# A change to a kernel

A Trainium2 kernel in raw Bass. Each change is traced through the code before it is run; then its result is given, and at the end why.

## The inputs

From the reference program:

~~~python
kernel_name = 'mk_xattn_ffn_d1_seqx_r4_b8bc81'
~~~

The reference program's inputs, by name, type and shape:

~~~text
x: float32 [8, 112, 1024]
ctx_4096: float32 [8, 375, 1024]
L0_xattn_Wq: float32 [1024, 4096]
L0_xattn_Wk: float32 [1024, 512]
L0_xattn_Wv: float32 [1024, 512]
L0_xattn_Wo: float32 [4096, 1024]
L0_ffn_gate_w: float32 [1024, 8]
L0_ffn_up_w: float32 [1024, 2048]
L0_ffn_down_w: float32 [2048, 1024]
L0_ffn_fc1_w: float32 [1024, 512]
L0_ffn_fc2_w: float32 [512, 1024]
L0_ffn_expert_w: float32 [512, 512]
L0_ffn_ln_gamma: float32 [1024]
L0_ffn_ln_beta: float32 [1024]
~~~

## The kernel

This version passes the check below. Parts that the changes do not touch are left out, as marked.

~~~python
from contextlib import ExitStack
import concourse.bass as bass
from concourse import mybir
F32 = mybir.dt.float32
F32R = mybir.dt.float32r
ALU = mybir.AluOpType
ACT = mybir.ActivationFunctionType
AX = mybir.AxisListType
P = 128
B, SQ, HID = 8, 112, 1024
SC = 375
NH, NKV, D = 32, 4, 128
G = NH // NKV
INT, LAT, NE = 2048, 512, 8
KEYS = SC + SQ
KP = 488
KT = KP // 4
# ... lines 18 to 30 stand in the diff
T_WO = T_Q + NH
T_FC1 = T_WO + NKV * NK
# ... lines 33 to 36 left out
EDGE = 4
SLAB_AT = (2 * list(range(EDGE)) + list(range(EDGE, NH - EDGE)) + 2 * list(range(NH - EDGE, NH))
           + list(range(T_WO, T_FC1)) + list(range(T_FC1 - NK, T_FC1))
           + 2 * list(range(T_FC1, T_EXP)) + list(range(T_EXP, N_SLABS)) + list(range(N_SLABS - NK, N_SLABS)))
P_Q2 = 2 * EDGE
# ... lines 42 to 55 left out
SEG1 = [g for r in range(4) for g in both("ln", r)] + weave(
    [("q", h * EDGE + m, m, h) for h in range(2) for m in range(EDGE)], {j: both("ln", 4 + j) for j in range(3)})
SEG_Q3 = [("q", P_Q3 + h * EDGE + m, NH - EDGE + m, h) for h in range(2) for m in range(EDGE)]
# ... lines 59 to 82 left out
C_SEG1 = 0
C_Q2 = C_SEG1 + len(SEG1)
C_Q3 = C_Q2 + 2 * (NH - 2 * EDGE)
C_KV = C_Q3 + len(SEG_Q3)
# ... lines 87 to 96 left out
H_SEG1 = hi_before(SEG1, 0)
H_Q2 = H_SEG1[-1]
H_Q3 = hi_before(SEG_Q3, H_Q2 + 2 * (NH - 2 * EDGE))
H_KV = H_Q3[-1]
H_SEG2 = hi_before(SEG2, H_KV + 8 * B)
H_FFN = H_SEG2[-1]
L_FFN = 2 * (LAT // P)
def xattn_ffn(nc, x, ctxT, slabs, wkv, gate, gamma, beta, out):
    with ExitStack() as top:
        def sb(name, cols, dt=F32):
            return top.enter_context(nc.sbuf_tensor(name, [P, cols], dt))
        def sem(name):
            return top.enter_context(nc.semaphore(name))
        def sems(name, n):
            return [sem(f"{name}{j}") for j in range(n)]
# ... lines 112 to 122 stand in the diff
        RC = sb("slab_split", 4 * SLAB, F32R)
        RD = sb("small_region", 2048, F32R)
        RAW = sb("slab_raw", 2 * SLAB)
        FB = sb("tile_region", 4096)
        YR = sb("y_region", NK * ROWS)
# ... lines 128 to 131 left out
        def part(t, at, n):
            return t[:, at:at + n]
        def f32(ap):
            return ap.bitcast(F32)
        def rows_hl(region, tiles):
            views, at_ = [], 0
            for first, end in PARTS:
                n = tiles * (end - first)
# ... lines 140 to 149 stand in the diff
        at = 0
        QB = [part(RB, at + s * 2 * QC, 2 * QC) for s in range(2)]
        at += 4 * QC
        KB = [part(RB, at + s * 2 * KP, 2 * KP) for s in range(2)]
        at += 4 * KP
        VB = [part(RB, at + s * 8 * D, 8 * D) for s in range(2)]
        assert at + 16 * D <= 8 * PIECE
# ... lines 157 to 165 stand in the diff
        CRAW = part(FB, 0, NK * SC).rearrange("p (k n) -> p k n", k=NK)
        PR = [part(FB, i * KP, KP) for i in range(QT)]
        XIN = [part(FB, s * HID, HID) for s in range(2)]
        XN = part(FB, 2 * HID, HID)
        BETA = part(FB, 3 * HID, HID)
        RWREP = part(FB, 0, ROWS).rearrange("p (r n) -> p r n", r=RT)
        RWB = part(FB, HID, ROWS)
        LGT = part(FB, 2 * HID, ROWS)
        RELU = part(FB, 3 * HID, 512)
        SQT = part(FB, 3 * HID + 512, 512)
        GAMMA = part(FB, 0, HID)
# ... lines 177 to 182 stand in the diff
        mv = small[:, 16:16 + 2 * RT].rearrange("p (r c) -> p r c", c=2)
        sd = small[:, 32:32 + RT]
# ... lines 185 to 197 left out
        LAST_USE.append([j for j in range(4) if order[j] is bank[5]][0])
# ... lines 199 to 201 left out
        def gb(c):
            return GB[c % 4]
        s_x = sems("x_loaded", RT)
        s_raw = sems("slab_loaded", 2)
        s_piece = sems("kv_piece_loaded", 2)
        s_ctx = sem("ctx_loaded")
# ... lines 208 to 214 stand in the diff
        s_x2st = sems("x2_stored", 2)
        s_misc = sem("gate_beta_loaded")
        s_gamma = sem("gamma_loaded")
        s_out = sems("out_stored", 2)
# ... lines 219 to 223 left out
        s_mm = sem("group_done")
        s_hi = sem("hi_of_group")
        s_ev = sem("group_taken")
        s_lo = sem("lo_of_tile")
        s_relu = sem("relu_done")
        s_whi = sem("slab_hi")
# ... lines 230 to 232 left out
        s_chi = sem("ctx_hi")
# ... lines 234 to 245 left out
        s_avl = sem("av_lo")
        s_zero = sem("y_zeroed")
# ... lines 248 to 252 left out
        s_o = sem("out_tile")
        top.enter_context(nc.allow_non_contiguous_dma(reason="scratch rows of 448 bytes"))
# ... lines 255 to 261 stand in the diff
            def load_slab(p, s, slab):
                sp.wait_ge(s_wlo, p - 1)
# ... lines 264 to 267 left out
            def next_slabs(p0, n):
                assert SLAB_AT[p0 + 2:p0 + n + 2] == list(range(SLAB_AT[p0 + 2], SLAB_AT[p0 + 2] + n))
                with sp.Fori(0, n // 2) as i:
                    for s in range(2):
                        load_slab(p0 + 2 + 2 * i + s, s, SLAB_AT[p0 + 2] + 2 * i + s)
            for r in range(RT):
                sp.dma_start(X7[:, r, :], x[r * P:(r + 1) * P, :]).then_inc(s_x[r], 16)
                if r in (3, 5):
                    s = (r - 3) // 2
# ... lines 277 to 300 stand in the diff
                    q_position(m + EDGE, g % 2, kv, g, C_Q2 + 2 * (m - EDGE))
            q_heads(0, EDGE, G - EDGE)
            with sp.Fori(1, NKV - 1) as kv:
                q_heads(kv, 0, G)
            sp.wait_ge(s_plo, NK)
            sp.dma_start(CRAW, ctxT[0]).then_inc(s_ctx, 16)
            q_heads(NKV - 1, 0, EDGE - 2)
# ... lines 308 to 315 stand in the diff
            next_slab(P_Q3)
            for p in range(P_Q3, P_WO):
                if p + 1 < P_WO:
                    next_slab(p + 1)
                if p == P_Q3 + EDGE:
# ... lines 321 to 334 stand in the diff
                    latents(b + 1, 1 - j)
                    sp.wait_ge(s_clo, b + 1)
# ... lines 337 to 351 stand in the diff
                        load_qk(0, u // 4, u // 4, u // 4)
                    if not more and u == 7:
                        for n in range(2):
                            load_v(n, n)
            with sp.Fori(0, B // 2 - 1) as i:
# ... lines 357 to 387 stand in the diff
            for s in range(2):
                sp.dma_start(XIN[s], x[s * P:(s + 1) * P, :]).then_inc(s_xin[s], 16)
            turns = slab_turns(SEG2)
            next_slab(P_SEG2)
            for j, g in enumerate(SEG2):
# ... lines 393 to 432 left out
        def _(pool):
            pool.memset(ident[:, :], 0.0).then_inc(s_const, 1)
            pool.memset(ones[:, :], 1.0).then_inc(s_const, 1)
# ... lines 436 to 442 stand in the diff
                pool.tensor_tensor(WS[s][1], RAWS[s], f32(WS[s][0]), ALU.subtract).then_inc(s_wlo, 1)
            def slabs_lo(p0, n):
                with pool.Fori(0, n // 2) as i:
                    for j in range(2):
                        slab_lo(p0 + 2 * i + j, 1 - j)
            def zero_pad(j):
                for l in range(2):
                    pool.memset(f32(HT[j][l][:, :, KEYS:KP]), 0.0).then_inc(s_pad, 1)
            def ctx_lo(b, j):
                pool.wait_ge(s_chi, b + 1)
                pool.tensor_tensor(HT[j][1][:, :, 0:SC], CRAW, f32(HT[j][0][:, :, 0:SC]),
                                   ALU.subtract).then_inc(s_clo, 1)
            slab_lo(0, 0)
            slabs_lo(1, P_Q3 + EDGE)
            slab_lo(P_Q3 + EDGE + 1, 1)
            pool.wait_ge(s_mm, C_Q3 + EDGE)
            pool.wait_ge(s_xt, XT_STORED)
            zero_pad(0)
            for p in range(P_Q3 + EDGE + 2, P_WO + 1):
                slab_lo(p, p % 2)
            pool.wait_ge(s_mm, C_KV)
            zero_pad(1)
            ctx_lo(1, 1)
# ... lines 466 to 473 stand in the diff
                for i in range(QT):
                    pool.wait_ge(s_rec, QT * n + i + 1)
                    pool.tensor_tensor(PR[i], PR[i], rrow[:, i:i + 1].broadcast_to([P, KP]),
# ... lines 477 to 484 stand in the diff
                slabs_lo(P_WO + 1 + kv * NK, NK)
            with pool.Fori(0, B - 1) as i:
                p_normalise((NKV - 1) * B + i + 1)
# ... lines 488 to 490 left out
            for j, g in enumerate(SEG2):
# ... lines 492 to 500 left out
        def _(act):
            def slab_hi(p, s, c):
                act.wait_ge(s_raw[s], 8 * p + 16 - 8 * s)
                act.wait_ge(s_mm, c)
                act.activation(WS[s][0], RAWS[s], ACT.Copy).then_inc(s_whi, 1)
            def next_hi(p0, n, c0):
                with act.Fori(0, n // 2) as i:
                    for s in range(2):
                        slab_hi(p0 + 1 + 2 * i + s, 1 - s, c0 + 4 * i + 2 * s)
            def hi(c, dst, src, scale=1.0):
                act.wait_ge(s_mm, c + 1)
                act.activation(dst, src, ACT.Copy, scale=scale).then_inc(s_hi, 1)
            def sqrt_var(r, n):
                act.wait_ge(s_agg, n + 1)
# ... lines 515 to 524 stand in the diff
            for r in range(2):
                sqrt_var(r, r)
            for j, g in enumerate(SEG1):
                c = C_SEG1 + j
                if g[0] == "ln":
# ... lines 530 to 532 left out
                    rows_hi(XT, r, h, c)
                    if (r, h) == (3, 1):
                        sqrt_var(4, 4)
                    if r == 1 and h == 1:
                        slab_hi(0, 0, c)
                else:
# ... lines 539 to 561 stand in the diff
            act.wait_ge(s_ev, C_Q2)
            with act.Fori(0, NK // 2 - 1) as i:
                for j in range(2):
# ... lines 565 to 572 stand in the diff
                act.activation(HT[j][0][:, :, 0:SC], CRAW, ACT.Copy).then_inc(s_chi, 1)
            for j, g in enumerate(SEG_Q3):
                _, p, m, h = g
                c = C_Q3 + j
                slab_hi(p + 1, (p + 1) % 2, c)
# ... lines 578 to 601 stand in the diff
                               accum_out=rowsum[:, i:i + 1]).then_inc(s_exp, 1)
            def attention(n, b, scores, av):
                for i in range(QT):
                    if av:
                        act.wait_ge(s_t, QT * (n - 1) + i + 1)
                        act.activation(PT[0][0:KT, :, i * P:(i + 1) * P],
                                       TB[RING[i]][0:KT, :].rearrange("p (t n) -> p t n", t=4),
                                       ACT.Copy).then_inc(s_pth, 1)
                    if scores and i >= 1:
                        exp(n, i - 1)
                if scores:
                    exp(n, QT - 1)
                if av:
                    for a in range(2):
# ... lines 616 to 622 stand in the diff
                    attention(kv * B + b + 1, b, True, True)
                next_hi(P_WO + kv * NK, NK, C_WO + kv * 2 * NK)
            with act.Fori(0, B - 1) as b:
                attention((NKV - 1) * B + b + 1, b, True, True)
            attention(NKV * B, B - 1, False, True)
# ... lines 628 to 634 left out
            for j, g in enumerate(SEG2):
# ... lines 636 to 643 left out
                if what == "exp":
                    n = PARTS[g[3]][1] - PARTS[g[3]][0]
                    act.wait_ge(s_ev, c + 1)
# ... lines 647 to 649 left out
            def up(p0, c0):
                with act.Fori(0, NK // 2) as i:
                    for s in range(2):
                        m = 2 * i + s
                        slab_hi(p0 + 1 + m, 1 - s, c0 + 2 * m)
                        for h, (first, end) in enumerate(PARTS):
                            c, n = c0 + 2 * m + h, end - first
                            act.wait_ge(s_mm, c + 1)
                            act.activation(RELU[:, 0:n], gb(C_FFN + 2 * s + h)[:, 0:n], ACT.Relu).then_inc(s_relu, 1)
                            act.wait_ge(s_ev, c + 1)
# ... lines 660 to 665 left out
            for j, g in enumerate(SEG3):
                if j in turns and turns[j] + 1 < N_POS:
                    slab_hi(turns[j] + 1, (turns[j] + 1) % 2, C_SEG3 + j + 1)
# ... lines 669 to 671 left out
        def _(dve):
# ... lines 673 to 676 left out
                dve.wait_ge(s_link, chain[0])
            def lo(c, h, dst, src, hi_of):
                dve.wait_ge(s_hi, h + 1)
                dve.tensor_tensor(dst, src, f32(hi_of), ALU.subtract).then_inc(s_ev, 1)
            def rows_lo(xt, r, h, c, nh):
                lo(c, nh, row_tile(xt, 1, r, h), gb(c)[:, :].rearrange("p (k n) -> p k n", k=4), row_tile(xt, 0, r, h))
            def mean_var(r, n, halves):
                for h in range(2):
                    ins = dve.bn_stats(stats[:, 6 * h:6 * h + 6], halves[h])
                link(ins)
# ... lines 687 to 691 left out
            def normalise(r, n, dst, src):
# ... lines 693 to 703 stand in the diff
            for r in range(2):
                x_stats(r)
            normalise(0, 0, X7[:, 0, :], X7[:, 0, :])
            for j, g in enumerate(SEG1):
                c = C_SEG1 + j
                if g[0] == "ln":
# ... lines 710 to 714 left out
                    rows_lo(XT, r, h, c, H_SEG1[j])
                    if (r, h) == (3, 1):
                        x_stats(4)
# ... lines 718 to 747 stand in the diff
            def max_of(n, i):
                dve.wait_ge(s_s, QT * n + i + 1)
                dve.reduce_max(negmax[:, i:i + 1], SB[RING[i]][:, 0:KEYS], AX.X, negate=True).then_inc(s_max, 1)
            def av_lo(n, b, a):
                dve.wait_ge(s_avh, 2 * n + a + 1)
                at_ = (slice(None), slice(4 * a, 4 * a + 4), bass.ds(b * SQ, SQ))
                dve.tensor_tensor(AT[1][at_], AV[a][:, 0:QH].rearrange("p (g n) -> p g n", g=4),
                                  f32(AT[0][at_]), ALU.subtract).then_inc(s_avl, 1)
            def attention(n, b, scores, av, pending=True):
                for i in range(QT):
                    if scores and i < QT - 1:
                        max_of(n, i)
                    if av and pending and i == QT - 1:
                        av_lo(n - 2, b - 1, 1)
                    if av:
                        dve.wait_ge(s_pth, QT * (n - 1) + i + 1)
                        cols = slice(i * P, (i + 1) * P)
                        dve.tensor_tensor(PT[1][0:KT, :, cols], TB[RING[i]][0:KT, :].rearrange("p (t n) -> p t n", t=4),
                                          f32(PT[0][0:KT, :, cols]), ALU.subtract).then_inc(s_ptl, 1)
                    if scores and i == 6:
                        reciprocal_sums(n, 0, 4)
                if scores:
                    max_of(n, QT - 1)
                    reciprocal_sums(n, 4, QT)
                if av:
                    av_lo(n - 1, b, 0)
            def add_to_y(c, c_static, m, h):
                dve.wait_ge(s_mm, c + 1)
                cols = slice(*PARTS[h])
                dve.tensor_tensor(Y[:, m, cols], Y[:, m, cols], gb(c_static)[:, 0:PARTS[h][1] - PARTS[h][0]],
                                  ALU.add).then_inc(s_ev, 1)
            def y_slabs(c0, c_static):
                with dve.Fori(0, NK // 2) as i:
# ... lines 781 to 788 stand in the diff
                    attention(kv * B + b + 1, b, True, True)
                av_lo(kv * B + B - 1, B - 1, 1)
                y_slabs(C_WO + kv * 2 * NK, C_WO)
            attention((NKV - 1) * B + 1, 0, True, True, False)
            with dve.Fori(1, B - 1) as b:
                attention((NKV - 1) * B + b + 1, b, True, True)
            attention(NKV * B, B - 1, False, True)
            av_lo(NKV * B - 1, B - 1, 1)
            dve.wait_ge(s_phi, 9)
            dve.tensor_tensor(GT[1][:, :, 0:NE], gate_raw[:, :].rearrange("p (k e) -> p k e", k=NK),
                              f32(GT[0][:, :, 0:NE]), ALU.subtract).then_inc(s_gs, 1)
            def x2_tile(c, r, h):
# ... lines 801 to 804 left out
                dve.tensor_tensor(XIN[r % 2][:, cols], XIN[r % 2][:, cols], gb(c)[:, :], ALU.add).then_inc(s_ev, 1)
                if h == 1:
                    dve.wait_ge(s_ev, c + 1)
                    mean_var(r, RT + r, [XIN[r % 2][:, 0:512], XIN[r % 2][:, 512:1024]])
                    normalise(r, RT + r, XN, XIN[r % 2])
            def routing_weights(c):
                dve.tensor_copy(lg, gb(c)[:, 0:RT * NE]).then_inc(s_ev, 1)
                dve.wait_ge(s_ev, c + 1)
# ... lines 813 to 819 left out
                for r in range(RT):
                    dve.tensor_scalar(RWREP[:, r, :], ones[:, :], rw[:, r:r + 1], None, ALU.mult).then_inc(s_rw, 1)
            n_lo = 0
            for j, g in enumerate(SEG2):
# ... lines 824 to 834 left out
                elif what == "logit":
                    dve.wait_ge(s_mm, c + 1)
                    dve.tensor_copy(LGT[0:NE, cols], gb(c)[0:NE, 0:n]).then_inc(s_ev, 1)
# ... lines 838 to 840 left out
                elif what == "routing":
                    cols = slice(*PARTS[g[1]])
                    dve.wait_ge(s_mm, c + 1)
                    dve.tensor_copy(RWB[:, cols], gb(c)[:, 0:cols.stop - cols.start]).then_inc(s_ev, 1)
                elif what == "exp":
                    dve.wait_ge(s_mm, c + 1)
                    dve.wait_ge(s_ev, c)
                    if n_lo:
                        dve.wait_ge(s_lo, n_lo)
                    dve.tensor_tensor(SQT[:, 0:n], gb(c)[:, 0:n], RWB[:, cols], ALU.mult).then_inc(s_ev, 1)
                    dve.wait_ge(s_hi, H_SEG2[j] + 1)
                    dve.tensor_tensor(IN[h][1][:, 4 + g[2], :], SQT[:, 0:n], f32(IN[h][0][:, 4 + g[2], :]),
                                      ALU.subtract).then_inc(s_lo, 1)
                    n_lo += 1
                elif what == "fc2":
                    dve.wait_ge(s_mm, c + 1)
                    dve.tensor_copy(Y[:, g[2], cols], gb(c)[:, 0:n]).then_inc(s_ev, 1)
            def up(f):
                with dve.Fori(0, NK // 2) as i:
                    for s in range(2):
                        for h, (first, end) in enumerate(PARTS):
# ... lines 862 to 864 left out
                            dve.scalar_tensor_tensor(out=SQT[:, 0:w], in0=gb(C_FFN + 2 * s + h)[:, 0:w], scalar=0.0,
                                                     in1=RELU[:, 0:w], op0=ALU.max, op1=ALU.mult).then_inc(s_ev, 1)
                            dve.wait_ge(s_hi, H_FFN + n + 1)
                            dve.tensor_tensor(IN[h][1][:, 2 * i + s, :], SQT[:, 0:w], f32(IN[h][0][:, 2 * i + s, :]),
                                              ALU.subtract).then_inc(s_lo, 1)
# ... lines 870 to 876 left out
            def z_out(c, r):
# ... lines 878 to 881 left out
                for h in range(2):
                    cols = slice(512 * h, 512 * h + 512)
                    dve.scalar_tensor_tensor(out=CEN[s][:, cols], in0=gb(c + h)[:, :], scalar=mv[:, r, 0:1],
                                             in1=GAMMA[:, cols], op0=ALU.subtract, op1=ALU.mult).then_inc(s_ev, 1)
                dve.wait_ge(s_ev, c + 2)
                dve.wait_ge(s_xin[s], 16 * ((RT + 1 - s) // 2 + r // 2 + 1))
                dve.scalar_tensor_tensor(out=CEN[s], in0=CEN[s], scalar=rs[:, r:r + 1], in1=XB[r],
                                         op0=ALU.mult, op1=ALU.add).then_inc(s_o, 1)
# ... lines 890 to 901 left out
        def _(pe):
            def bank_free(c):
                pe.wait_ge(s_ev, c - 3)
            def three(out_ap, w, a, first, last):
                pe.matmul(out_ap, w[0], a[0], start=first, stop=False)
                pe.matmul(out_ap, w[0], a[1], start=False, stop=False)
# ... lines 908 to 918 stand in the diff
                return AT[l][:, k, PARTS[h][0]:PARTS[h][1]]
# ... lines 920 to 924 left out
            def transposes(c, src):
                if c >= 4:
                    bank_free(c)
                for k in range(4):
                    last = pe.transpose(gb(c)[:, k * P:(k + 1) * P], src(k), ident[:, :])
                last.then_inc(s_mm, 1)
            pe.wait_ge(s_const, 3)
            for j, g in enumerate(SEG1):
                c = C_SEG1 + j
# ... lines 934 to 938 left out
                else:
                    _, p, m, h = g
# ... lines 941 to 955 stand in the diff
            with pe.Fori(0, B // 2) as i:
                for j in range(2):
# ... lines 958 to 961 left out
                    for u in range(8):
                        bank_free(C_KV + 8 * b + u)
                        dst = gb(C_KV + u)
# ... lines 965 to 978 left out
            def attention(n, s, loads, scores, with_av, ev):
                for i in range(QT):
                    if with_av:
                        pe.wait_ge(s_pn, QT * (n - 1) + i + 1)
                        if i < 3 and ev is not None:
                            pe.wait_ge(s_ev, ev - 3 + LAST_USE[i])
                        if i >= 3:
                            pe.wait_ge(s_ptl, QT * (n - 1) + FREED_BY[i])
                        for t in range(4):
                            last = pe.transpose(TB[RING[i]][0:KT, t * P:(t + 1) * P], PR[i][:, t * KT:(t + 1) * KT],
                                                ident[:, :])
                        last.then_inc(s_t, 1)
                    if scores:
                        if i == 0:
                            pe.wait_ge(s_qk[s], loads)
                        if i >= 3 or with_av:
                            pe.wait_ge(s_exp, QT * n + FREED_BY[i])
                        three(SB[RING[i]][:, 0:KP], [QB[s][:, l * QC + i * P:l * QC + (i + 1) * P] for l in range(2)],
                              [KB[s][:, l * KP:(l + 1) * KP] for l in range(2)], True, True).then_inc(s_s, 1)
                    if with_av:
                        if i == 3:
                            pe.wait_ge(s_v[1 - s], loads_of_v(n, s))
                            pe.wait_ge(s_avl, 1 + 2 * (n - 1))
                            if ev is not None:
                                pe.wait_ge(s_ev, ev - 3 + LAST_USE[3])
                        if i == 5:
                            pe.wait_ge(s_ptl, QT * (n - 1) + 4)
                            av(1 - s, 0, [0, 1])
                        if i == 6:
                            av(1 - s, 0, [2, 3]).then_inc(s_av, 1)
                        if i == 6:
                            pe.wait_ge(s_avl, 2 * n)
                            pe.wait_ge(s_ptl, QT * n)
                            av(1 - s, 1, range(4)).then_inc(s_av, 1)
# ... lines 1013 to 1020 stand in the diff
                        n = kv * B + 2 * i + j + 1
                        attention(n, 1 - j, loads_of_qk(n, 1 - j), True, True,
                                  C_WO + kv * 2 * NK if j == 0 else None)
                with pe.Fori(0, NK // 2) as i:
                    for s in range(2):
                        m = 2 * i + s
                        pe.wait_ge(s_wlo, P_WO + kv * NK + m + 1)
                        for h in range(2):
                            pe.wait_ge(s_avl, 2 + 2 * B * kv + (10, 2 * B)[h])
                            product(s, of_attention, h, 0, G, 0, C_WO + kv * 2 * NK + 2 * m + h, C_WO + 2 * s + h)
# ... lines 1031 to 1038 left out
            for j, g in enumerate(SEG2):
# ... lines 1040 to 1042 left out
                if what == "wo":
                    pe.wait_ge(s_avl, 2 + 2 * B * (NKV - 1) + (10 if j == 0 else 2 * B))
                    product(g[1] % 2, of_attention, g[3], 0, G, 0, c, c)
                elif what == "y":
                    if g[2] == 0:
                        pe.wait_ge(s_ev, ev_of["wo", int(g[1] >= 4)])
# ... lines 1049 to 1053 left out
                elif what == "fc1":
                    pe.wait_ge(s_ev, ev_of["n", g[3]])
                    product(g[1] % 2, of_parts(X2), g[3], 0, NK, 0, c, c)
                elif what == "logit":
                    pe.wait_ge(s_gs, 1)
                    pe.wait_ge(s_ev, ev_of["n", g[3]])
# ... lines 1060 to 1064 left out
                elif what == "logitT":
                    bank_free(c)
                    pe.wait_ge(s_ev, ev_of["logit", 1])
# ... lines 1068 to 1078 left out
                elif what == "exp":
                    pe.wait_ge(s_ev, ev_of["fc1", g[3]])
# ... lines 1081 to 1100 left out
            for j, g in enumerate(SEG3):
# ... lines 1102 to 1107 left out
                else:
                    if g[2] == 0:
                        pe.wait_ge(s_ev, ev_of["down", int(g[1] >= 4)])
# ... lines 1111 to 1144 left out
~~~

## The check

Each version is built for the chip and then run in the instruction-level simulator with its race detector on. The run must end, and the outputs must be finite and agree with the reference within bounds. A version can fail by a data race, a semaphore race, a deadlock, NaN or inf, wrong values, a read of memory that it has not written, or a refusal by the build. The simulator fills memory that was never written with NaN and refuses most reads of bytes that still belong to an earlier tile.

## Change 1, to the kernel above

~~~diff
--- before.py
+++ after.py
@@ -18,13 +18,15 @@
 ROWS = B * SQ
 RT = ROWS // P
 PARTS = ((0, 4 * P), (4 * P, ROWS))
+HALF = ROWS // 2
 NK = HID // P
 QC = G * SQ
 QT = QC // P
 QH = QC // 2
 SLAB = NK * P
 SCALE = float(D) ** -0.5
-XT_STORED = 16 * NK * 4
+XT_STORED = 16 * NK
+PAIRS = NH // 2
 FREE = 16
 EPS = 1e-5
 T_Q = 0
@@ -112,11 +114,11 @@
         def dram(name, shape):
             return nc.dram_tensor(name, shape, F32).ap()
         xt_d = dram("xt_scratch", (P, 2, NK, ROWS))
-        q_d = dram("q_scratch", (NKV, P, 2, G, ROWS))
+        q_d = dram("q_scratch", (NKV, P, B, 2, QC))
         k_d = dram("k_scratch", (NKV, B, P, 2 * KP))
-        v_d = dram("v_scratch", (NKV, B, KT, 2, 4, D))
+        v_d = dram("v_scratch", (NKV, B, P, 8 * D))
         k_f = k_d.rearrange("h b p c -> (h b) p c")
-        v_f = v_d.rearrange("h b p l t d -> (h b) p (l t d)")
+        v_f = v_d.rearrange("h b p c -> (h b) p c")
         x2_d = dram("x2_beta_scratch", (ROWS, HID))
         RA = sb("act_region", 2 * 2 * NK * KP, F32R)
         RB = sb("mid_region", 16384, F32R)
@@ -140,10 +142,11 @@
                 views.append([part(region, at_ + l * n, n).rearrange("p (k n) -> p k n", k=tiles) for l in range(2)])
                 at_ += 2 * n
             return views
-        XT = rows_hl(RA, NK)
+        XTA = part(RA, 0, 2 * NK * ROWS).rearrange("p (l k n) -> p l k n", l=2, k=NK)
+        XT = [XTA[:, l] for l in range(2)]
         AT = [part(RA, l * NK * ROWS, NK * ROWS).rearrange("p (g n) -> p g n", g=G) for l in range(2)]
-        HT = [[part(RA, (2 * j + l) * NK * KP, NK * KP).rearrange("p (k n) -> p k n", k=NK)
-               for l in range(2)] for j in range(2)]
+        HTA = [part(RA, 2 * j * NK * KP, 2 * NK * KP).rearrange("p (l k n) -> p l k n", l=2, k=NK) for j in range(2)]
+        HT = [[HTA[j][:, l] for l in range(2)] for j in range(2)]
         IN = rows_hl(RA, NK)
         PIECE = 2 * 512
         WKV = [[part(RB, (2 * j + l) * PIECE, PIECE) for l in range(2)] for j in range(8)]
@@ -157,9 +160,8 @@
         PT = [part(RB, 8 * PIECE + l * 4 * QC, 4 * QC).rearrange("p (t n) -> p t n", t=4) for l in range(2)]
         X2 = rows_hl(RB, NK)
         WS = [[part(RC, (2 * s + l) * SLAB, SLAB) for l in range(2)] for s in range(2)]
-        KVST = [[part(RD, (2 * s + l) * 512, 512) for l in range(2)] for s in range(2)]
-        QSTV = [part(RD, s * 1024, 1024).rearrange("p (l n) -> p l n", l=2) for s in range(2)]
-        KVSTV = QSTV
+        KST = [[part(RD, (2 * s + l) * 512, 512) for l in range(2)] for s in range(2)]
+        KSTV = [part(RD, s * 1024, 1024).rearrange("p (l n) -> p l n", l=2) for s in range(2)]
         GT = [part(RD, l * NK * P, NK * P).rearrange("p (k n) -> p k n", k=NK) for l in range(2)]
         RAWS = [part(RAW, s * SLAB, SLAB) for s in range(2)]
         PRAW = [part(FB, j * PIECE, PIECE) for j in range(2)]
@@ -177,6 +179,9 @@
         CEN = [part(FB, (2 + s) * HID, HID) for s in range(2)]
         XB = [part(FB, HID, HID)] + [f32(part(RD, s * HID, HID)) for s in range(2)]
         XB += XB[0:2] + RAWS
+        QST = [part(YR, s * 4 * ROWS, 4 * ROWS).bitcast(F32R).rearrange("p (b l g n) -> p b l g n", b=B, l=2, g=2)
+               for s in range(2)]
+        VST = part(YR, 0, 8 * NKV * D).bitcast(F32R).rearrange("p (h l t d) -> p h l t d", h=NKV, l=2, t=4)
         X7 = YR[:, :].rearrange("p (r n) -> p r n", r=RT)
         Y = YR[:, :].rearrange("p (k n) -> p k n", k=NK)
         stats = small[:, 0:12]
@@ -208,7 +213,8 @@
         s_lat = sems("latents_loaded", 2)
         s_xt = sem("xt_stored")
         s_qst = sems("q_stored", 2)
-        s_kvst = sems("kv_stored", 2)
+        s_kst = sems("k_stored", 2)
+        s_vst = sem("v_stored")
         s_qk = sems("qk_loaded", 2)
         s_v = sems("v_loaded", 2)
         s_xin = sems("x_again", 2)
@@ -255,7 +261,13 @@
         block = top.enter_context(nc.Block())
         def piece(j, l):
             return RB[:, bass.ds((2 * j + l) * PIECE, PIECE)]
+        def q_half(slot, l, gg, h):
+            return QST[slot][:, 4 * h:4 * h + 4, l, gg, :]
+        def batches(t):
+            return t[:, 0:HALF].rearrange("p (b n) -> p b n", b=4)
         def row_tile(xt, l, r, h):
+            if xt is XT:
+                return XT[l][:, 4 * h:4 * h + 4, r * P:(r + 1) * P]
             return xt[r // 4][l][:, 4 * h:4 * h + 4, (r % 4) * P:(r % 4 + 1) * P]
         @block.sync
         def _(sp):
@@ -277,24 +289,24 @@
                     sp.dma_start(RAWS[s], slabs[s]).then_inc(s_raw[s], 16)
             for j in range(2):
                 sp.dma_start(PRAW[j], wkv[j]).then_inc(s_piece[j], 16)
-            def store_q(kv, g, h, c, slot):
+            def store_pair(kv, g, c, slot):
                 sp.wait_ge(s_ev, c + 1)
-                first, end = PARTS[h]
-                sp.dma_start(q_d[kv, :, :, g, first:end],
-                             f32(QSTV[slot][:, :, 0:end - first])).then_inc(s_qst[slot], 16)
-            def store_q_of(segment, c0, p):
+                sp.dma_start(q_d[kv, :, :, :, g * SQ:(g + 2) * SQ].rearrange("p b l c -> p (b l) c"),
+                             part(YR, slot * 4 * ROWS, 4 * ROWS).rearrange("p (b c) -> p b c", b=2 * B)
+                             ).then_inc(s_qst[slot], 16)
+            def store_pair_of(segment, c0, p):
                 for j, g in enumerate(segment):
-                    if g[0] == "q" and g[1] == p:
-                        store_q(g[2] // G, g[2] % G, g[3], c0 + j, g[1] % 2)
+                    if g[0] == "q" and g[1] == p and g[2] % 2 == 1 and g[3] == 1:
+                        store_pair(g[2] // G, g[2] % G - 1, c0 + j, g[2] // 2 % 2)
             next_slab(0)
             for p in range(2 * EDGE):
                 if p + 1 < 2 * EDGE:
                     next_slab(p + 1)
-                store_q_of(SEG1, C_SEG1, p)
-            def q_position(p, s, m_hi, m_lo, c):
+                store_pair_of(SEG1, C_SEG1, p)
+            def q_position(p, s, kv, g, c):
                 load_slab(p + 2, s, p + 2 - EDGE)
-                for h in range(2):
-                    store_q(m_hi, m_lo, h, c + h, h)
+                if g % 2 == 1:
+                    store_pair(kv, g - 1, c + 1, g // 2 % 2)
             def q_heads(kv, first, n):
                 for g in range(first, first + n):
                     m = kv * G + g
@@ -308,8 +320,8 @@
             for g in range(EDGE - 2, G - EDGE):
                 m = (NKV - 1) * G + g
                 next_slab(m + EDGE)
-                for h in range(2):
-                    store_q(NKV - 1, g, h, C_Q2 + 2 * (m - EDGE) + h, h)
+                if g % 2 == 1:
+                    store_pair(NKV - 1, g - 1, C_Q2 + 2 * (m - EDGE) + 1, g // 2 % 2)
             def latents(b, j):
                 for l in range(2):
                     sp.dma_start(f32(HT[j][l][:, :, SC:KEYS]), xt_d[:, l, :, bass.ds(b * SQ, SQ)]).then_inc(s_lat[j], 16)
@@ -321,14 +333,12 @@
                     sp.wait_ge(s_mm, C_Q3 + EDGE)
                     sp.wait_ge(s_xt, XT_STORED)
                     latents(0, 0)
-                store_q_of(SEG_Q3, C_Q3, p)
+                store_pair_of(SEG_Q3, C_Q3, p)
             def load_qk(kv, b, n, s):
-                for l in range(2):
-                    sp.dma_start(f32(QB[s])[:, l * QC:(l + 1) * QC].rearrange("p (g c) -> p g c", g=G),
-                                 q_d[kv, :, l, :, bass.ds(b * SQ, SQ)]).then_inc(s_qk[s], 16)
+                sp.dma_start(f32(QB[s]).rearrange("p (l c) -> p l c", l=2), q_d[kv, :, b, :, :]).then_inc(s_qk[s], 16)
                 sp.dma_start(f32(KB[s]), k_f[n]).then_inc(s_qk[s], 16)
             def load_v(n, s):
-                sp.dma_start(f32(VB[s])[0:KT, :], v_f[n]).then_inc(s_v[s], 16)
+                sp.dma_start(f32(VB[s]), v_f[n]).then_inc(s_v[s], 16)
             def kv_batch(b, j, more):
                 if more:
                     sp.wait_ge(s_mm, C_KV + 8 * b)
@@ -337,15 +347,14 @@
                     sp.dma_start(CRAW, ctxT[b + 1]).then_inc(s_ctx, 16)
                 for u in range(8):
                     s = u % 2
-                    sp.wait_ge(s_ev, C_KV + 8 * b + u + 1)
+                    if u < 4 or u == 7:
+                        sp.wait_ge(s_ev, C_KV + 8 * b + u + 1)
                     if u < 4:
                         sp.dma_start(k_d[u, b].rearrange("p (l c) -> p l c", l=2),
-                                     f32(KVSTV[s][:, :, 0:KP])).then_inc(s_kvst[s], 16)
-                    else:
-                        for l in range(2):
-                            sp.dma_start(v_d[:, b, :, l, u - 4, :].rearrange("h p d -> p h d"),
-                                         f32(KVST[s][l])[0:KT, :].rearrange("p (h d) -> p h d", h=NKV)
-                                         ).then_inc(s_kvst[s], 16)
+                                     f32(KSTV[s][:, :, 0:KP])).then_inc(s_kst[s], 16)
+                    if u == 7:
+                        sp.dma_start(v_d[:, b].rearrange("h p c -> p h c"),
+                                     part(YR, 0, 8 * NKV * D).rearrange("p (h c) -> p h c", h=NKV)).then_inc(s_vst, 16)
                     if not more and u == 3:
                         sp.wait_ge(s_mm, C_WO - 4)
                     if not more and u in (3, 5):
@@ -357,31 +366,33 @@
                 for j in range(2):
                     kv_batch(2 * i + j, j, True)
             kv_batch(B - 2, 0, True)
+            sp.wait_ge(s_vst, FREE + 16 * (B - 1))
             for s in range(2):
-                sp.wait_ge(s_qst[s], FREE + 16 * NH)
-                sp.wait_ge(s_kvst[s], FREE + 16 * (B - 1) * (2 + 4))
+                sp.wait_ge(s_qst[s], FREE + 16 * PAIRS // 2)
+                sp.wait_ge(s_kst[s], FREE + 16 * (B - 1) * 2)
             kv_batch(B - 1, 1, False)
+            sp.wait_ge(s_vst, FREE + 16 * B)
             for s in range(2):
-                sp.wait_ge(s_kvst[s], FREE + 16 * B * (2 + 4))
+                sp.wait_ge(s_kst[s], FREE + 16 * B * 2)
             def attention_loads(kv, b, n, s):
                 sp.wait_ge(s_s, QT * n)
                 load_qk(kv, b, n + 1, 1 - s)
                 sp.wait_ge(s_av, 2 * n)
                 load_v(n + 1, 1 - s)
-            def loads_of_steps(kv, b0, n_steps):
+            def loads_of_steps(kv, n_steps):
                 with sp.Fori(0, n_steps // 2) as i:
                     for j in range(2):
-                        b = b0 + 2 * i + j
+                        b = 2 * i + j
                         attention_loads(kv, b + 2, kv * B + b + 1, 1 - j)
             with sp.Fori(0, NKV - 1) as kv:
-                loads_of_steps(kv, 0, B - 2)
+                loads_of_steps(kv, B - 2)
                 for j in range(2):
                     attention_loads(kv + 1, j, kv * B + B - 1 + j, 1 - j)
                 with sp.Fori(0, NK // 2) as i:
                     for s in range(2):
                         p = P_WO + 2 + kv * NK + 2 * i + s
                         load_slab(p, s, T_WO + 2 + kv * NK + 2 * i + s)
-            loads_of_steps(NKV - 1, 0, B - 2)
+            loads_of_steps(NKV - 1, B - 2)
             sp.wait_ge(s_t, QT * NKV * B)
             sp.dma_start(BETA, beta.partition_broadcast(P)).then_inc(s_misc, 16)
             sp.dma_start(gate_raw[:, :], gate).then_inc(s_misc, 16)
@@ -436,7 +447,7 @@
             pool.wait_ge(s_const, 2)
             pool.affine_select(out=ident[:, :], in_=ident[:, :], compare_op=ALU.not_equal, fill=1.0, base=0,
                                pattern=[[-1, P]], channel_multiplier=1).then_inc(s_const, 1)
-            for n, (free, count) in enumerate([*((q, FREE) for q in (*s_qst, *s_kvst)), (s_avl, 2)]):
+            for n, (free, count) in enumerate([*((q, FREE) for q in (*s_qst, *s_kst, s_vst)), (s_avl, 2)]):
                 pool.memset(small[:, 212 + n:213 + n], 0.0).then_inc(free, count)
             def slab_lo(p, s):
                 pool.wait_ge(s_whi, p + 1)
@@ -466,8 +477,6 @@
             with pool.Fori(1, B // 2) as i:
                 for j in range(2):
                     ctx_lo(2 * i + j, j)
-            pool.wait_ge(s_ev, C_SEG1 + len(SEG1))
-            pool.memset(YR[:, :], 0.0).then_inc(s_zero, 1)
             pool.wait_ge(s_clo, B)
             pool.memset(FB[:, 0:QT * KP].rearrange("p (i c) -> p i c", i=QT)[:, :, KEYS:KP], 0.0).then_inc(s_zero, 1)
             def p_normalise(n):
@@ -477,8 +486,10 @@
                                        ALU.mult).then_inc(s_pn, 1)
             p_normalise(0)
             for s in range(2):
-                pool.wait_ge(s_kvst[s], FREE + 16 * B * (2 + 4))
+                pool.wait_ge(s_kst[s], FREE + 16 * B * 2)
             pool.memset(f32(RD[:, :]), 0.0).then_inc(s_gz, 1)
+            pool.wait_ge(s_vst, FREE + 16 * B)
+            pool.memset(YR[:, :], 0.0).then_inc(s_zero, 1)
             with pool.Fori(0, NKV - 1) as kv:
                 with pool.Fori(0, B) as i:
                     p_normalise(kv * B + i + 1)
@@ -515,10 +526,9 @@
                 act.activation(sd[:, r:r + 1], mv[:, r, 1:2], ACT.Sqrt, bias=eps_ap).then_inc(s_sd, 1)
             def rows_hi(xt, r, h, c):
                 hi(c, row_tile(xt, 0, r, h), gb(c)[:, :].rearrange("p (k n) -> p k n", k=4))
-            def q_hi(c, c_static, h, slot, freed):
-                act.wait_ge(s_qst[slot], FREE + freed)
-                n = PARTS[h][1] - PARTS[h][0]
-                hi(c, QSTV[slot][:, 0, 0:n], gb(c_static)[:, 0:n], SCALE)
+            def q_hi(c, c_static, h, gg, slot, stored):
+                act.wait_ge(s_qst[slot], FREE + 16 * stored)
+                hi(c, q_half(slot, 0, gg, h), batches(gb(c_static)), SCALE)
             eps_ap = small[:, 208:209]
             act.wait_ge(s_link, 1)
             turns = slab_turns(SEG1)
@@ -539,23 +549,21 @@
                     _, p, m, h = g
                     if p == 0:
                         slab_hi(1, 1, c)
-                    q_hi(c, c, h, p % 2, 16 * (p // 2))
+                    q_hi(c, c, h, m % 2, m // 2 % 2, m // 4)
                     if j in turns:
                         slab_hi(turns[j] + 1, (turns[j] + 1) % 2, c + 1)
-            def q_positions(i):
+            def q_pair(i, j):
                 for s in range(2):
-                    c = C_Q2 + 4 * i + 2 * s
-                    slab_hi(P_Q2 + 2 * i + s + 1, 1 - s, c)
+                    c = C_Q2 + 8 * i + 4 * j + 2 * s
+                    slab_hi(P_Q2 + 4 * i + 2 * j + s + 1, 1 - s, c)
                     for h in range(2):
-                        q_hi(c + h, C_Q2 + 2 * s + h, h, h, 16 * EDGE + 32 * i + 16 * s)
+                        q_hi(c + h, C_Q2 + 2 * s + h, h, s, j, EDGE // 4 + i)
             def q_with_piece(i, j, more):
                 k = 2 * i + j
                 act.wait_ge(s_piece[j], 16 * (i + 1))
                 act.activation(piece(k, 0), PRAW[j], ACT.Copy).then_inc(s_phi, 1)
-                for h, (first, end) in enumerate(PARTS):
-                    for l in range(2):
-                        act.dma_start(xt_d[:, l, k, first:end], f32(XT[h][l][:, k, :])).then_inc(s_xt, 16)
-                q_positions(k)
+                act.dma_start(xt_d[:, :, k, :], f32(XTA[:, :, k, :])).then_inc(s_xt, 16)
+                q_pair(i, j)
                 if more:
                     act.wait_ge(s_plo, k + 1)
                     act.dma_start(PRAW[j], wkv[k + 2]).then_inc(s_piece[j], 16)
@@ -565,8 +573,9 @@
                     q_with_piece(i, j, True)
             for j in range(2):
                 q_with_piece(NK // 2 - 1, j, False)
-            with act.Fori(NK, (NH - 2 * EDGE) // 2) as i:
-                q_positions(i)
+            with act.Fori(NK // 2, (NH - 2 * EDGE) // 4) as i:
+                for j in range(2):
+                    q_pair(i, j)
             def ctx_hi(b, j, c):
                 act.wait_ge(s_ctx, 16 * (b + 1))
                 act.wait_ge(s_mm, c)
@@ -578,24 +587,29 @@
                 if j == EDGE:
                     act.wait_ge(s_xt, XT_STORED)
                     ctx_hi(0, 0, c)
-                q_hi(c, c, h, p % 2, 16 * (NH - EDGE + (j // 2)))
-            def kv_hi(b, j, before, more):
+                q_hi(c, c, h, m % 2, m // 2 % 2, m // 4)
+            def v_heads(t):
+                return t[0:KT, :].rearrange("p (h d) -> p h d", h=NKV)
+            def kv_hi(b, j, more):
                 if more:
                     ctx_hi(b + 1, 1 - j, C_KV + 8 * b)
                 for u in range(8):
-                    s, c = u % 2, C_KV + u
-                    p, n = (P, KP) if u < 4 else (KT, 512)
-                    act.wait_ge(s_kvst[s], FREE + before + [0, 0, 16, 16, 32, 32, 64, 64][u])
-                    hi(C_KV + 8 * b + u, KVST[s][0][0:p, 0:n], gb(c)[0:p, 0:n])
+                    c = C_KV + 8 * b + u
+                    if u < 4:
+                        act.wait_ge(s_kst[u % 2], FREE + 32 * b + 16 * (u // 2))
+                        hi(c, KST[u % 2][0][:, 0:KP], gb(C_KV + u)[:, 0:KP])
+                    else:
+                        act.wait_ge(s_vst, FREE + 16 * b)
+                        hi(c, VST[0:KT, :, 0, u - 4, :], v_heads(gb(C_KV + u)))
             for s in range(2):
-                act.wait_ge(s_qst[s], FREE + 16 * NH)
+                act.wait_ge(s_qst[s], FREE + 16 * PAIRS // 2)
             act.wait_ge(s_link, 1)
             act.activation(small[:, 209:210], eps_ap, ACT.Exp)
             with act.Fori(0, B // 2 - 1) as i:
                 for j in range(2):
-                    kv_hi(2 * i + j, j, (2 * i + j) * 96, True)
-            kv_hi(B - 2, 0, (B - 2) * 96, True)
-            kv_hi(B - 1, 1, (B - 1) * 96, False)
+                    kv_hi(2 * i + j, j, True)
+            kv_hi(B - 2, 0, True)
+            kv_hi(B - 1, 1, False)
             def exp(n, i):
                 act.wait_ge(s_max, QT * n + i + 1)
                 act.activation(PR[i][:, 0:KEYS], SB[RING[i]][:, 0:KEYS], ACT.Exp, bias=negmax[:, i:i + 1],
@@ -616,7 +630,7 @@
                         act.wait_ge(s_av, 2 * (n - 1) + a + 1)
                         act.activation(AT[0][:, 4 * a:4 * a + 4, bass.ds(b * SQ, SQ)],
                                        AV[a][:, 0:QH].rearrange("p (g n) -> p g n", g=4), ACT.Copy).then_inc(s_avh, 1)
-            act.wait_ge(s_zero, 2)
+            act.wait_ge(s_zero, 1)
             attention(0, 0, True, False)
             with act.Fori(0, NKV - 1) as kv:
                 with act.Fori(0, B) as b:
@@ -693,11 +707,10 @@
                 reciprocal_sd(r, n)
                 dve.tensor_scalar(dst, src, mv[:, r, 0:1], rs[:, r:r + 1], ALU.subtract, ALU.mult).then_inc(s_xn, 1)
             link(dve.memset(small[:, 208:209], EPS))
-            def q_lo(nh, c_static, h, slot):
-                n = PARTS[h][1] - PARTS[h][0]
+            def q_lo(nh, c_static, h, gg, slot):
                 dve.wait_ge(s_hi, nh + 1)
-                dve.scalar_tensor_tensor(out=QSTV[slot][:, 1, 0:n], in0=gb(c_static)[:, 0:n], scalar=SCALE,
-                                         in1=f32(QSTV[slot][:, 0, 0:n]), op0=ALU.mult, op1=ALU.subtract).then_inc(s_ev, 1)
+                dve.scalar_tensor_tensor(out=q_half(slot, 1, gg, h), in0=batches(gb(c_static)), scalar=SCALE,
+                                         in1=f32(q_half(slot, 0, gg, h)), op0=ALU.mult, op1=ALU.subtract).then_inc(s_ev, 1)
             def x_stats(r):
                 dve.wait_ge(s_x[r], 16)
                 mean_var(r, r, [X7[:, r, 0:512], X7[:, r, 512:1024]])
@@ -718,30 +731,32 @@
                         normalise(4, 4, X7[:, 4, :], X7[:, 4, :])
                 else:
                     _, p, m, h = g
-                    q_lo(H_SEG1[j], c, h, p % 2)
-            def q_positions(i):
+                    q_lo(H_SEG1[j], c, h, m % 2, m // 2 % 2)
+            def q_pair(i, j):
                 for s in range(2):
                     for h in range(2):
-                        q_lo(H_Q2 + 4 * i + 2 * s + h, C_Q2 + 2 * s + h, h, h)
+                        q_lo(H_Q2 + 8 * i + 4 * j + 2 * s + h, C_Q2 + 2 * s + h, h, s, j)
             with dve.Fori(0, NK // 2) as i:
                 for j in range(2):
                     k = 2 * i + j
                     dve.wait_ge(s_phi, k + 1)
                     dve.tensor_tensor(piece(k, 1), PRAW[j], f32(piece(k, 0)), ALU.subtract).then_inc(s_plo, 1)
-                    q_positions(k)
-            with dve.Fori(NK, (NH - 2 * EDGE) // 2) as i:
-                q_positions(i)
+                    q_pair(i, j)
+            with dve.Fori(NK // 2, (NH - 2 * EDGE) // 4) as i:
+                for j in range(2):
+                    q_pair(i, j)
             for j, g in enumerate(SEG_Q3):
-                q_lo(H_Q3[j], C_Q3 + j, g[3], g[1] % 2)
+                q_lo(H_Q3[j], C_Q3 + j, g[3], g[2] % 2, g[2] // 2 % 2)
                 if j == EDGE:
                     dve.wait_ge(s_chi, 1)
                     dve.tensor_tensor(HT[0][1][:, :, 0:SC], CRAW, f32(HT[0][0][:, :, 0:SC]),
                                       ALU.subtract).then_inc(s_clo, 1)
             with dve.Fori(0, B) as b:
-                for u in range(8):
-                    s = u % 2
-                    p, n = (P, KP) if u < 4 else (KT, 512)
-                    lo(None, H_KV + 8 * b + u, KVST[s][1][0:p, 0:n], gb(C_KV + u)[0:p, 0:n], KVST[s][0][0:p, 0:n])
+                for u in range(4):
+                    lo(None, H_KV + 8 * b + u, KST[u % 2][1][:, 0:KP], gb(C_KV + u)[:, 0:KP], KST[u % 2][0][:, 0:KP])
+                for t in range(4):
+                    lo(None, H_KV + 8 * b + 4 + t, VST[0:KT, :, 1, t, :],
+                       gb(C_KV + 4 + t)[0:KT, :].rearrange("p (h d) -> p h d", h=NKV), VST[0:KT, :, 0, t, :])
             def reciprocal_sums(n, first, end):
                 dve.wait_ge(s_exp, QT * n + end)
                 dve.reciprocal(rrow[:, first:end], rowsum[:, first:end]).then_inc(s_rec, end - first)
@@ -781,8 +796,8 @@
                     for s in range(2):
                         for h in range(2):
                             add_to_y(c0 + 4 * i + 2 * s + h, c_static + 2 * s + h, 2 * i + s, h)
+            attention(0, 0, True, False)
             dve.wait_ge(s_zero, 2)
-            attention(0, 0, True, False)
             with dve.Fori(0, NKV - 1) as kv:
                 attention(kv * B + 1, 0, True, True, False)
                 with dve.Fori(1, B) as b:
@@ -908,11 +923,13 @@
                 return pe.matmul(out_ap, w[1], a[0], start=False, stop=last)
             def product(s, acts, h, k0, nk, w0, c, c_static):
                 bank_free(c)
-                n = PARTS[h][1] - PARTS[h][0]
+                n = HALF if acts is of_xt else PARTS[h][1] - PARTS[h][0]
                 for k in range(nk):
                     w = [WS[s][l][:, (w0 + k) * P:(w0 + k + 1) * P] for l in range(2)]
                     last = three(gb(c_static)[:, 0:n], w, [acts(l, k0 + k, h) for l in range(2)], k == 0, k == nk - 1)
                 last.then_inc(s_mm, 1)
+            def of_xt(l, k, h):
+                return XT[l][:, k, h * HALF:(h + 1) * HALF]
             def of_parts(tiles):
                 return lambda l, k, h: tiles[h][l][:, k, :]
             def of_attention(l, k, h):
@@ -941,15 +958,15 @@
                     if m == 0:
                         pe.wait_ge(s_ev, 8 if h == 0 else c)
                     slab_split(p)
-                    product(p % 2, of_parts(XT), h, 0, NK, 0, c, c)
+                    product(p % 2, of_xt, h, 0, NK, 0, c, c)
             with pe.Fori(0, (NH - 2 * EDGE) // 2) as i:
                 for s in range(2):
                     pe.wait_ge(s_wlo, P_Q2 + 2 * i + s + 1)
                     for h in range(2):
-                        product(s, of_parts(XT), h, 0, NK, 0, C_Q2 + 4 * i + 2 * s + h, C_Q2 + 2 * s + h)
+                        product(s, of_xt, h, 0, NK, 0, C_Q2 + 4 * i + 2 * s + h, C_Q2 + 2 * s + h)
             for j, (_, p, m, h) in enumerate(SEG_Q3):
                 slab_split(p)
-                product(p % 2, of_parts(XT), h, 0, NK, 0, C_Q3 + j, C_Q3 + j)
+                product(p % 2, of_xt, h, 0, NK, 0, C_Q3 + j, C_Q3 + j)
             pe.wait_ge(s_plo, 8)
             def wkv(which, k, l, first, n):
                 return WKV[which * 4 + k // 2][l][:, (k % 2) * 512 + first:(k % 2) * 512 + first + n]
@@ -1013,8 +1030,8 @@
             def loads_of_v(n, s):
                 return 8 * (n + 1) if s == 1 else 8 * n
             def loads_of_qk(n, s):
-                return 24 * (n + 1) if s == 1 else 24 * (n + 2)
-            attention(0, 0, 48, True, False, None)
+                return 16 * (n + 1) if s == 1 else 16 * (n + 2)
+            attention(0, 0, 32, True, False, None)
             with pe.Fori(0, NKV - 1) as kv:
                 with pe.Fori(0, B // 2) as i:
                     for j in range(2):
~~~

### Trace

1. Hunks in order.
- Constants: `HALF` = 448, `XT_STORED` = 16*8 = 128, `PAIRS` = 16.
- Scratch: `q_d` becomes (NKV, P, B, 2, QC); `v_d` gets 128 rows.
- RA views: `XT` changes from two column parts to one tensor `XTA` (l, k, n). `HTA` is added and `HT` keeps its addresses.
- RD: `QSTV` is gone; `KST`/`KSTV` replace `KVST`.
- YR: new `QST` slots and `VST`.
- Semaphores: `s_kst`, `s_vst`.
- Helpers: `q_half`, `batches`, and `row_tile` for `XT`.
- SP: one store per pair of heads, one q load, full-height V load, K and V stores, new final counts.
- Pool: initial credits, YR memset moved later.
- ACT: `q_hi`, `q_pair`, one `XTA` store per k, `ctx_hi` context, `kv_hi`, `s_zero` wait 1.
- DVE: `q_lo`, `q_pair`, K and V lo, `s_zero` wait moved.
- PE: `of_xt` with 448 columns, `loads_of_qk`.

2. Q stage slots. Slot s is YR 3584s..3584s+3584, laid out b, l, g, n, so one batch takes 2*2*112 = 448. `q_half` for h=0 covers b 0..3 and h=1 covers b 4..7. `gb[:, 0:448]` seen as (4, 112) matches that, and 448 fp32 fit one 2 KiB bank. Does the store agree? The source is split into 16 runs of 224 in (b l) order, and the destination is `q_d[kv,:,:,:,g*SQ:(g+2)*SQ]` as (b l) c. The shapes are equal and the order is the same.

3. Q credits. Heads m=0,1 use slot 0 and m=2,3 use slot 1, with `m // 4` = 0 earlier stores. `q_pair(0,0)` is m=4,5: it waits `FREE + 16*1`, which is the store of pair (0,1). The middle trip i=3, j=1 is m=18,19: slot 1, 4 stores before it (m=3,7,11,15), and EDGE//4+3 = 4. The last trip i=5, j=1 is m=26,27: 6 stores before it, and 1+5 = 6. `SEG_Q3` with m=28 gives 7. The total is 8 per slot, and `FREE + 16 * PAIRS // 2` = 16+128. Each slot has one store in flight, so partial increments cannot stand in for a full count. The counts agree.

4. Does the Q stage overwrite X7 rows still needed? X7 row r is at YR 1024r. In `SEG1` the rows 4, 5, 6 are woven around q items 0, 1, 2. Items 0 and 1 (h=0) write slot 0, batches 0..3, which is 0..1792: rows 0 and 1, already transposed. Item 2 writes 3584..5376: rows 3, 4 and 5. Its `hi` waits `s_mm, c + 1`, and the Trainium skill says MATMULs complete in program order, so the earlier transposes have finished. With either placement by `weave`, whose body is left out, row 5 precedes item 2, and row 6 at 6144 is outside the write. The h=1 items come after all rows. This closes.

5. The XT store: ACT issues `xt_d[:, :, k, :]` from `XTA[:, :, k, :]`, 8 DMAs of 16 = 128 = `XT_STORED`. The lo halves come from DVE, and `act.wait_ge(s_ev, C_Q2)` stands before the loop. Waiters use only the full total.

6. The new RA addresses. `XTA` is l=0 at 0..7168 and l=1 at 7168..14336, with tile k at 896k. `HT[0]` occupies 0..7808: hi at 0..3904 and lo at 3904..7808. Formerly `rows_hl` put columns 0..511 of XT at 0..8192 and columns 512..895 at 8192..14336. Then `HT[0]` lay wholly inside the h=0 part. Does anything write `HT[0]` while XT is still read?

7. `SEG_Q3` is `for h in range(2) for m in range(EDGE)`, unchanged: groups C_Q3+0..3 are h=0 and C_Q3+4..7 are h=1. After four groups these writers start:
- Pool: `pool.wait_ge(s_mm, C_Q3 + EDGE)`, `s_xt`, then `zero_pad(0)`.
- SP: `sp.wait_ge(s_mm, C_Q3 + EDGE)`, `s_xt`, then `latents(0, 0)`.
- ACT: at j == EDGE, `ctx_hi(0, 0, c)` with `act.wait_ge(s_mm, c)`, c = C_Q3+4, then the Copy into `HT[0][0][:, :, 0:SC]`.

8. The reader: PE groups C_Q3+4..7 call `product(p % 2, of_xt, 1, ...)` with `XT[l][:, k, 448:896]`. For l=0 that is 896k+448..896k+896. For k=0 it is 448..895. `HT[0][0]` tile 0 writes 0..374 and tile 1 writes 488..862, so 488..862 collides. `zero_pad(0)` writes 487 (tile 0's column 487), and `latents` writes 375..486, meeting the read range from 448. For k=1 the read is 1344..1791, and `HT[0][0]` tile 3 writes 1464..1838.

9. Is there an order between them? All three writers need only `s_mm` = C_Q3+4, which group C_Q3+3 supplies. Group C_Q3+4 needs `bank_free` (s_ev up to C_Q3+1) and `slab_split`; neither is a wait on the writers' completion, and no wait makes the writers follow C_Q3+7. ACT's context copy precedes its own `q_hi` for C_Q3+4. Even if PE were fast for one group, groups +5..+7 still read the same XT columns, and +7 must wait for s_ev = C_Q3+4 only. DVE takes group +4 and then writes `HT[0][1]` at 3904..7808, also over XT[0]. The old layout made this early start safe; the new one does not, and the printed `SEG_Q3` and waits are not moved. This is a race on RA.

10. K and V stages. The K wait `FREE + 32*b + 16*(u//2)` gives 16, 16, 32, 32 for b=0, with one store in flight per slot. The final count is 16+256. V: `s_vst` is 16 per batch, and hi waits `FREE + 16*b`. The V store reads partitions 122..127 too; those YR bytes were written by X7 and QST. `VST` 0..4096 overlaps both Q slots, and ACT first waits for all Q stores.

11. QK loads are now 2 DMAs = 32 per load: n=0 needs 32, n=1 slot 1 gives 16*2 = 32, and n=2 slot 0 gives 64. These match. The dropped waits for u=4..6 leave the `u == 5` load, whose overwritten key weights are covered by `sp.wait_ge(s_mm, C_WO - 4)` at u=3.

12. YR zero: Pool waits `s_vst` 16+128 before the memset, and DVE waits `s_zero` 2 before Y is used. `attention(0, ...)` runs before that wait, so `p_normalise(0)` gets its `s_rec` and no cycle arises. ACT needs only the PR padding, which is increment 1.

13. Weighing: counts, staging and loads close. The one fault is steps 6 to 9: context, latents and padding for batch 0 go into RA 0..7808 while the h=1 products of `SEG_Q3` read XT there. No printed wait orders them, on any schedule. It may also give wrong values, but the race detector should report the unordered accesses first.

Verdict before the run: it fails with a data race (chance of passing: 4 in 100).

### Result

The version failed with a data race.

~~~text
RaceCondition: Single-core race (core 0)
WRITE(act_region) without proper synchronization with prior op READ(act_region) which is PE instruction #1499, but this WRITE is only synchronized with PE instructions through #1496.
Prior Instruction I-4444 :  PE Matmult out=[dt.float32@bank4_set:[[512, 128], [1, 448]]] in=[dt.float32r@act_region_set+448:[[15616, 128], [1, 448]], dt.float32r@slab_split_set+1024:[[4096, 128], [1, 128]]] start_tensor_calc=False stop_tensor_calc=False tile_size=(128, 128) tile_position=(0, 0) 
Current Instruction I-1549 : ACT Activation wait:S[group_done]>=74 out=[dt.float32r@act_region_set:[[15616, 128], [488, 8], [1, 375]]] in=[dt.float32@tile_region_set:[[4096, 128], [1, 3000]], 0, 1, 0] func=ActivationFunctionType.Copy  update:S[ctx_hi]++1
~~~

## Trying a fix

Steps 7 to 9 found this: `group_done>=74` is C_Q3+4, and matmul I-4444 still reads `act_region` at +448, the second half in `XTA`. Every writer of `HT[0]` has to follow group_done 78 (C_KV), and the slab loads and q halves must not wait behind it.

~~~diff
--- before.py
+++ after.py
@@ -330,9 +330,8 @@
                 if p + 1 < P_WO:
                     next_slab(p + 1)
-                if p == P_Q3 + EDGE:
-                    sp.wait_ge(s_mm, C_Q3 + EDGE)
-                    sp.wait_ge(s_xt, XT_STORED)
-                    latents(0, 0)
                 store_pair_of(SEG_Q3, C_Q3, p)
+            sp.wait_ge(s_mm, C_KV)
+            sp.wait_ge(s_xt, XT_STORED)
+            latents(0, 0)
             def load_qk(kv, b, n, s):
                 sp.dma_start(f32(QB[s]).rearrange("p (l c) -> p l c", l=2), q_d[kv, :, b, :, :]).then_inc(s_qk[s], 16)
@@ -467,10 +466,9 @@
             slabs_lo(1, P_Q3 + EDGE)
             slab_lo(P_Q3 + EDGE + 1, 1)
-            pool.wait_ge(s_mm, C_Q3 + EDGE)
-            pool.wait_ge(s_xt, XT_STORED)
-            zero_pad(0)
             for p in range(P_Q3 + EDGE + 2, P_WO + 1):
                 slab_lo(p, p % 2)
             pool.wait_ge(s_mm, C_KV)
+            pool.wait_ge(s_xt, XT_STORED)
+            zero_pad(0)
             zero_pad(1)
             ctx_lo(1, 1)
@@ -585,8 +583,7 @@
                 c = C_Q3 + j
                 slab_hi(p + 1, (p + 1) % 2, c)
-                if j == EDGE:
-                    act.wait_ge(s_xt, XT_STORED)
-                    ctx_hi(0, 0, c)
                 q_hi(c, c, h, m % 2, m // 2 % 2, m // 4)
+            act.wait_ge(s_xt, XT_STORED)
+            ctx_hi(0, 0, C_KV)
             def v_heads(t):
                 return t[0:KT, :].rearrange("p (h d) -> p h d", h=NKV)
@@ -748,8 +745,7 @@
             for j, g in enumerate(SEG_Q3):
                 q_lo(H_Q3[j], C_Q3 + j, g[3], g[2] % 2, g[2] // 2 % 2)
-                if j == EDGE:
-                    dve.wait_ge(s_chi, 1)
-                    dve.tensor_tensor(HT[0][1][:, :, 0:SC], CRAW, f32(HT[0][0][:, :, 0:SC]),
-                                      ALU.subtract).then_inc(s_clo, 1)
+            dve.wait_ge(s_chi, 1)
+            dve.tensor_tensor(HT[0][1][:, :, 0:SC], CRAW, f32(HT[0][0][:, :, 0:SC]),
+                              ALU.subtract).then_inc(s_clo, 1)
             with dve.Fori(0, B) as b:
                 for u in range(4):
~~~

Latents, padding and both context halves now follow group_done 78, and the `s_xt` waits for the `XT` stores are kept, so all reads of `XT` precede them. Each of the four engines first finishes its `SEG_Q3` slabs, halves and stores, so the last four groups need nothing from the moved lines and no cycle appears. No semaphore total changes. The remaining risk is a second fault that this race hid in the new V staging in `YR` or the shorter waits of `kv_batch`; their counts close in the trace. Chance of passing: 85 in 100.

The patched version passed the check.

The run confirms that the patched order removes the race and lets all engines finish; the patched version was not run on a chip. It cures the fault: the `HT[0]` writes now follow the last `XT` read, group C_Q3+7. It gives up the overlap of batch 0's context split, latents and padding with the last four query groups. The layout and the paired stores stay. The four moved places were tested together, so no hunk is proven alone.

## Why change 1 failed

The early write was safe before because `rows_hl` kept the h=0 columns in RA 0..8192, which holds all of `HT[0]`; once the h=0 products and the `XT` stores were done, no read of those bytes remained. The l, k, n layout interleaves both halves there.

The rule is the check's race rule, and the Trainium skill, on its page "Trainium Architecture — The Big Picture", calls unsynchronised concurrent access to the same memory by the engines a real hazard. A chip would be harmed: later h=1 products can read context in place of XT (not run).

The trace in hindsight. The forecast before the first run was right. Steps 6 to 9 decided it. The message confirms the ACT writer; the Pool, SP and DVE writes to other columns of `HT[0]`, which also overlap XT, were not reported.

Step 9 has one false phrase: "+7 must wait for s_ev = C_Q3+4 only". Its slab also needs `s_wlo`, which follows `slab_hi(p + 1, ...)` at j=6, issued by ACT after the context copy. So group +7 likely follows that copy, and the damage is firmer than stated. Group +6 is in the same place: its slab's high half is issued at j=5, also after the copy, and Pool splits the slabs of both groups after `zero_pad(0)`. Step 13's "No printed wait orders them, on any schedule" is therefore too wide: for groups +6 and +7 the copy and the padding likely come first, in the wrong order, while groups +4 and +5 are not ordered with them. The body of `slab_split`, on which this rests, is left out, as is `weave`, on which step 4 leans.

The pass of the patched version supports the closings on Q, K and V credits in steps 3, 10, 11 and 12 in the simulator.

To carry over. When a tensor's layout changes inside a region that a later tensor reuses, recompute which columns each early-released writer covers and which the remaining readers still need, because a wait after half of the products holds only while that half owns those bytes.
